# Transformer block: normalisation, rotary attention, block-quantised GELU feed-forward, residual sum

A Trainium2 kernel in raw Bass, and a series of changes to it. Each change is traced through the code, then its result is given.

Stage one normalises the tokens, transposes them into high and low `F32R` parts, block-quantises the two feed-forward weights, and writes the input plus the feed-forward result to DRAM through the two slots of `y_out`. Stage two runs attention for 32 head pairs as a software pipeline of 256 chunks of 256 query rows; step `(i, k)` handles chunk `c = i * 16 + k` and tiles `t = 2 * c` and `t + 1`. Each engine has its own instruction stream with an unrolled head, a `Fori` loop and an unrolled close, and explicit semaphores are the only link between streams. The projections and the output products share the PSUM tensor `w_ps`, which `bank_free` guards; the value products use `o_ps`, and the transposed probabilities use `t_ps`. The vector engine adds each scaled output to rows of `y`, which the sync engine stores and reloads once per batch.

## The inputs

The reference program's inputs, by name, type and shape:

~~~text
L0_attn_x: float32 [4, 1024, 256]
L0_attn_w_qkv: float32 [6144, 256]
L0_attn_w_out: float32 [256, 2048]
L0_ffn_up_kernel: float32 [256, 1024]
L0_ffn_up_bias: float32 [1024]
L0_ffn_down_kernel: float32 [1024, 256]
L0_ffn_down_bias: float32 [256]
~~~

## The kernel

This version passes the check below.

~~~python
import math
from contextlib import ExitStack
import numpy as np
import concourse.bass as bass
from concourse import mybir
F32 = mybir.dt.float32
F32R = mybir.dt.float32r
U32 = mybir.dt.uint32
ACT = mybir.ActivationFunctionType
ALU = mybir.AluOpType
AXX = mybir.AxisListType.X
BATCH, SEQ, DIM = 4, 1024, 256
HEADS, HEAD = 16, 128
FF = 1024
P = 128
TOK = BATCH * SEQ
TILES = TOK // P
BT = SEQ // P
CT = DIM // P
FT = FF // P
BLOCK = 32
SCALE = 1.0 / math.sqrt(HEAD)
EPS = 1e-5
HALF = SEQ // 2
PAIRS = BATCH * HEADS // 2
PAIRS_PER_SEQ = HEADS // 2
CHUNK = 2 * P
WCOLS = 6 * HEAD
def stage_one(nc, d):
    with ExitStack() as ctx:
        def sb(name, shape, dt=F32):
            return ctx.enter_context(nc.sbuf_tensor(name, shape, dt))
        def sem(name):
            return ctx.enter_context(nc.semaphore(name))
        ident = sb("ident1", [P, P])
        x_all = sb("x_all", [P, TILES, DIM])
        xn = sb("xn", [P, BT, DIM])
        square = sb("square", [P, DIM])
        neg_mean = sb("neg_mean", [P, TILES])
        sum_sq = sb("sum_sq", [P, TILES])
        var = sb("var", [P, TILES])
        rstd0 = sb("rstd0", [P, TILES])
        rstd = sb("rstd", [P, TILES])
        newton = sb("newton", [P, TILES])
        minus_half = sb("minus_half", [P, TILES])
        xnt_hi = sb("xnt_hi", [P, CT, TOK], F32R)
        xnt_lo = sb("xnt_lo", [P, CT, TOK], F32R)
        w_rows = [sb("up_rows", [P, FT * DIM]), sb("down_rows", [P, CT * FF])]
        w_abs = sb("w_abs", [P, 2048])
        w_acc = sb("w_acc", [P, 2048])
        amax = sb("amax", [P, 2048 // BLOCK])
        scale_half = sb("scale_half", [P, 2048 // BLOCK])
        inv_scale = sb("inv_scale", [P, 2048 // BLOCK])
        up_w = sb("up_w", [P, CT, FF], F32R)
        down_w = sb("down_w", [P, FT, DIM], F32R)
        up_bias = sb("up_bias", [P, FT])
        down_bias = sb("down_bias", [P, DIM])
        g_full = sb("g_full", [P, 2, HALF])
        g_hi = sb("g_hi", [P, 4, HALF], F32R)
        g_lo = sb("g_lo", [P, 4, HALF], F32R)
        y_out = sb("y_out", [P, 2, 4, DIM])
        bank = [ctx.enter_context(nc.psum_tensor(f"bankA{i}", [P, 512], F32)) for i in range(2)]
        y_ps = ctx.enter_context(nc.psum_tensor("y_ps", [P, 4, 512], F32))
        x_loaded = [sem(f"x_loaded{b}") for b in range(BATCH)]
        small_loaded = sem("small_loaded")
        rows_loaded = [sem("up_rows_loaded"), sem("down_rows_loaded")]
        mean_ready = sem("mean_ready")
        squares_ready = sem("squares_ready")
        var_ready = sem("var_ready")
        guess_ready = sem("guess_ready")
        half_ready = sem("half_ready")
        xn_ready = sem("xn_ready")
        xt_ready = sem("xt_ready")
        xt_hi_ready = sem("xt_hi_ready")
        xt_lo_ready = sem("xt_lo_ready")
        xb_ready = sem("xb_ready")
        vchain = sem("vchain")
        quant_ready = sem("quant_ready")
        wt_ready = sem("wt_ready")
        wt_copied = sem("wt_copied")
        up_ready = sem("up_ready")
        gelu_ready = sem("gelu_ready")
        g_hi_ready = sem("g_hi_ready")
        g_lo_ready = sem("g_lo_ready")
        down_ready = sem("down_ready")
        y_ready = sem("y_ready")
        y_stored = [sem(f"y_stored{s}") for s in range(2)]
        xt_stored = sem("xt_stored")
        block = ctx.enter_context(nc.Block())
        GROUPS = TOK // HALF
        @block.sync
        def _(sp):
            for b in range(BATCH):
                sp.dma_start(x_all[:, b * BT:(b + 1) * BT, :], d["x"][b]).then_inc(x_loaded[b], 16)
                if b == 0:
                    sp.dma_start(ident[:, :], d["ident"]).then_inc(small_loaded, 16)
                    sp.dma_start(up_bias[:, :], d["up_bias"]).then_inc(small_loaded, 16)
                    sp.dma_start(down_bias[:, :], d["down_bias"].to_broadcast([P, DIM])).then_inc(small_loaded, 16)
            for n, name in enumerate(("up_rows", "down_rows")):
                sp.dma_start(w_rows[n][:, :], d[name]).then_inc(rows_loaded[n], 16)
            for b in range(BATCH):
                sp.wait_ge(xt_lo_ready, 4 * (b + 1))
                cols = slice(b * SEQ, (b + 1) * SEQ)
                sp.dma_start(d["xnt"][0, :, :, cols], xnt_hi[:, :, cols].bitcast(F32)).then_inc(xt_stored, 16)
                sp.dma_start(d["xnt"][1, :, :, cols], xnt_lo[:, :, cols].bitcast(F32)).then_inc(xt_stored, 16)
            with sp.Fori(0, GROUPS // 2) as g2:
                for s in range(2):
                    sp.wait_ge(y_ready, g2 * 2 + s + 1)
                    sp.dma_start(d["y"][:, bass.ds(g2 * 8 + 4 * s, 4), :], y_out[:, s, :, :]).then_inc(y_stored[s], 16)
            for s in range(2):
                sp.wait_ge(y_stored[s], 16 * (GROUPS // 2))
            sp.wait_ge(xt_stored, 32 * BATCH)
        @block.gpsimd
        def _(pool):
            nc.gpsimd.memset(minus_half[:, :], -0.5).then_inc(half_ready, 1)
            pool.wait_ge(half_ready, 1)
            for b in range(BATCH):
                t = slice(b * BT, (b + 1) * BT)
                pool.wait_ge(var_ready, b + 1)
                nc.gpsimd.tensor_tensor(rstd0[:, t], var[:, t], minus_half[:, t], ALU.pow).then_inc(guess_ready, 1)
            pool.wait_ge(small_loaded, 48)
            for b in range(BATCH):
                pool.wait_ge(xn_ready, b + 1)
                for t in range(b * BT, (b + 1) * BT):
                    nc.gpsimd.tensor_tensor(x_all[:, t, :], x_all[:, t, :], down_bias[:, :], ALU.add).then_inc(xb_ready, 1)
        @block.scalar
        def _(act):
            for b in range(BATCH):
                act.wait_ge(mean_ready, b + 1)
                for t in range(b * BT, (b + 1) * BT):
                    nc.scalar.activation(square[:, :], x_all[:, t, :], ACT.Square, bias=neg_mean[:, t:t + 1],
                                         accum_out=sum_sq[:, t:t + 1]).then_inc(squares_ready, 1)
                    act.wait_ge(squares_ready, t + 1)
                for n in range(4):
                    act.wait_ge(xt_ready, 4 * b + n + 1)
                    c, h = n // 2, n % 2
                    cols = slice(b * SEQ + h * HALF, b * SEQ + (h + 1) * HALF)
                    nc.scalar.activation(xnt_hi[:, c, cols], bank[n % 2][:, :], ACT.Copy).then_inc(xt_hi_ready, 1)
            for n in range(8):
                act.wait_ge(wt_ready, n + 1)
                if n < 4:
                    dst = up_w[:, n // 2, (n % 2) * 512:(n % 2 + 1) * 512]
                else:
                    dst = down_w[:, 2 * (n - 4):2 * (n - 4) + 2, :].rearrange("p a b -> p (a b)")
                nc.scalar.activation(dst, bank[n % 2][:, :], ACT.Copy).then_inc(wt_copied, 1)
            def gelu(g, f):
                act.wait_ge(up_ready, g * FT + f + 1)
                if f >= 2:
                    act.wait_ge(g_lo_ready, g * FT + (f - 1))
                else:
                    act.wait_ge(g_lo_ready, g * FT + (f - 1) + 0) if not isinstance(g, int) else None
                nc.scalar.activation(g_full[:, f % 2, :], bank[f % 2][:, :], ACT.Gelu_apprx_tanh,
                                     bias=up_bias[:, f:f + 1]).then_inc(gelu_ready, 1)
            for f in range(FT):
                gelu(0, f)
            with act.Fori(1, GROUPS) as g:
                for f in range(FT):
                    gelu(g, f)
        @block.vector
        def _(dve):
            chain = [0]
            def link(ins):
                chain[0] += 1
                ins.then_inc(vchain, 1)
                dve.wait_ge(vchain, chain[0])
            def statistics(b):
                t = slice(b * BT, (b + 1) * BT)
                dve.wait_ge(x_loaded[b], 16)
                link(nc.vector.tensor_reduce(neg_mean[:, t], x_all[:, t, :], AXX, ALU.add))
                nc.vector.tensor_scalar(neg_mean[:, t], neg_mean[:, t], -1.0 / DIM, None,
                                        ALU.mult).then_inc(mean_ready, 1)
            def normalise(b):
                t = slice(b * BT, (b + 1) * BT)
                dve.wait_ge(squares_ready, (b + 1) * BT)
                nc.vector.tensor_scalar(var[:, t], sum_sq[:, t], 1.0 / DIM, EPS, ALU.mult, ALU.add).then_inc(var_ready, 1)
                dve.wait_ge(guess_ready, b + 1)
                link(nc.vector.tensor_tensor(newton[:, t], rstd0[:, t], rstd0[:, t], ALU.mult))
                link(nc.vector.tensor_tensor(newton[:, t], newton[:, t], var[:, t], ALU.mult))
                link(nc.vector.tensor_scalar(newton[:, t], newton[:, t], -0.5, 1.5, ALU.mult, ALU.add))
                link(nc.vector.tensor_tensor(rstd[:, t], rstd0[:, t], newton[:, t], ALU.mult))
                if b >= 1:
                    dve.wait_ge(xt_ready, 4 * b)
                for i in range(BT):
                    n = b * BT + i
                    last = nc.vector.tensor_scalar(xn[:, i, :], x_all[:, n, :], neg_mean[:, n:n + 1],
                                                   rstd[:, n:n + 1], ALU.add, ALU.mult)
                last.then_inc(xn_ready, 1)
            def low_parts(b):
                for n in range(4):
                    dve.wait_ge(xt_hi_ready, 4 * b + n + 1)
                    c, h = n // 2, n % 2
                    cols = slice(b * SEQ + h * HALF, b * SEQ + (h + 1) * HALF)
                    nc.vector.tensor_tensor(xnt_lo[:, c, cols], bank[n % 2][:, :], xnt_hi[:, c, cols].bitcast(F32),
                                            ALU.subtract).then_inc(xt_lo_ready, 1)
            def quantise(n):
                rows = w_rows[n]
                blocks = lambda a: a[:, :].rearrange("p (a b) -> p a b", b=BLOCK)
                wide = lambda a: a[:, :].rearrange("p (a o) -> p a o", o=1).to_broadcast([P, 2048 // BLOCK, BLOCK])
                dve.wait_ge(rows_loaded[n], 16)
                nc.vector.tensor_scalar(w_abs[:, :].bitcast(U32), rows[:, :].bitcast(U32), 0x7FFFFFFF, None,
                                        ALU.bitwise_and).then_inc(vchain, 1)
                chain[0] += 1
                link(nc.vector.tensor_reduce(amax[:, :], blocks(rows), AXX, ALU.max, apply_absolute_value=True))
                link(nc.vector.tensor_scalar(amax[:, :], amax[:, :], 1e-30, None, ALU.max))
                link(nc.vector.tensor_scalar(amax[:, :].bitcast(U32), amax[:, :].bitcast(U32), 0x7F800000, None,
                                             ALU.bitwise_and))
                link(nc.vector.tensor_scalar(scale_half[:, :], amax[:, :], 0.125, None, ALU.mult))
                link(nc.vector.reciprocal(inv_scale[:, :], amax[:, :]))
                link(nc.vector.tensor_scalar(inv_scale[:, :], inv_scale[:, :], 4.0, None, ALU.mult))
                link(nc.vector.tensor_tensor(blocks(w_abs), blocks(w_abs), wide(inv_scale), ALU.mult))
                link(nc.vector.tensor_scalar(w_acc[:, :], w_abs[:, :], 5.0, 2.0, ALU.is_ge, ALU.mult))
                for mid in (3.5, 2.5):
                    link(nc.vector.scalar_tensor_tensor(w_acc[:, :], w_abs[:, :], mid, w_acc[:, :], ALU.is_ge, ALU.add))
                link(nc.vector.tensor_scalar(w_acc[:, :], w_acc[:, :], 2.0, None, ALU.mult))
                for mid in (1.75, 1.25, 0.75, 0.25):
                    link(nc.vector.scalar_tensor_tensor(w_acc[:, :], w_abs[:, :], mid, w_acc[:, :], ALU.is_ge, ALU.add))
                link(nc.vector.tensor_tensor(blocks(w_acc), blocks(w_acc), wide(scale_half), ALU.mult))
                nc.vector.tensor_scalar(rows[:, :].bitcast(U32), rows[:, :].bitcast(U32), 0x80000000, None,
                                        ALU.bitwise_and).then_inc(vchain, 1)
                chain[0] += 1
                dve.wait_ge(vchain, chain[0])
                nc.vector.tensor_tensor(rows[:, :].bitcast(U32), rows[:, :].bitcast(U32), w_acc[:, :].bitcast(U32),
                                        ALU.bitwise_or).then_inc(quant_ready, 1)
                dve.wait_ge(quant_ready, n + 1)
            statistics(0)
            for b in range(BATCH):
                if b + 1 < BATCH:
                    statistics(b + 1)
                normalise(b)
                low_parts(b)
            quantise(0)
            quantise(1)
            def split_gelu(g, f):
                dve.wait_ge(gelu_ready, g * FT + f + 1)
                if f >= 4 or not isinstance(g, int):
                    dve.wait_ge(down_ready, g * FT + f - 3)
                nc.vector.tensor_copy(g_hi[:, f % 4, :], g_full[:, f % 2, :]).then_inc(g_hi_ready, 1)
                dve.wait_ge(g_hi_ready, g * FT + f + 1)
                nc.vector.tensor_tensor(g_lo[:, f % 4, :], g_full[:, f % 2, :], g_hi[:, f % 4, :].bitcast(F32),
                                        ALU.subtract).then_inc(g_lo_ready, 1)
            def sum_rows(g, s, g2):
                dve.wait_ge(down_ready, g * FT + FT)
                if g2 is not None:
                    dve.wait_ge(y_stored[s], g2 * 16)
                t = 4 * g
                nc.vector.tensor_tensor(y_out[:, s, :, :], y_ps[:, :, 0:DIM], x_all[:, bass.ds(t, 4), :],
                                        ALU.add).then_inc(y_ready, 1)
            dve.wait_ge(xb_ready, TILES)
            for g in range(2):
                for f in range(FT):
                    split_gelu(g, f)
                sum_rows(g, g, None)
            with dve.Fori(1, GROUPS // 2) as g2:
                for s in range(2):
                    g = g2 * 2 + s
                    for f in range(FT):
                        split_gelu(g, f)
                    sum_rows(g, s, g2)
        @block.tensor
        def _(pe):
            pe.wait_ge(small_loaded, 48)
            for b in range(BATCH):
                pe.wait_ge(xn_ready, b + 1)
                for n in range(4):
                    c, h = n // 2, n % 2
                    if 4 * b + n >= 2:
                        pe.wait_ge(xt_lo_ready, 4 * b + n - 1)
                    for i in range(4):
                        last = nc.tensor.transpose(bank[n % 2][:, i * P:(i + 1) * P],
                                                   xn[:, 4 * h + i, c * P:(c + 1) * P], ident[:, :])
                    last.then_inc(xt_ready, 1)
            pe.wait_ge(xt_lo_ready, 4 * BATCH)
            for n in range(8):
                k = n // 4
                pe.wait_ge(quant_ready, k + 1)
                if n >= 2:
                    pe.wait_ge(wt_copied, n - 1)
                for i in range(4):
                    if k == 0:
                        col = (4 * (n % 2) + i) * DIM + (n // 2) * P
                    else:
                        col = (i % 2) * FF + (2 * (n - 4) + i // 2) * P
                    last = nc.tensor.transpose(bank[n % 2][:, i * P:(i + 1) * P], w_rows[k][:, col:col + P], ident[:, :])
                last.then_inc(wt_ready, 1)
            pe.wait_ge(wt_copied, 8)
            def up(g, f, first):
                if not first:
                    pe.wait_ge(gelu_ready, g * FT + f - 1)
                for n in range(2 * CT):
                    c, part = n // 2, (xnt_hi, xnt_lo)[n % 2]
                    last = nc.tensor.matmul(bank[f % 2][:, :], up_w[:, c, f * P:(f + 1) * P],
                                            part[:, c, bass.ds(g * HALF, HALF)], start=(n == 0), stop=(n == 2 * CT - 1))
                last.then_inc(up_ready, 1)
            def down(g, f, first):
                pe.wait_ge(g_lo_ready, g * FT + f + 1)
                if f == 0 and not first:
                    pe.wait_ge(y_ready, g)
                for t in range(4):
                    for n, part in enumerate((g_hi, g_lo)):
                        last = nc.tensor.matmul(y_ps[:, t, 0:DIM], part[:, f % 4, t * P:(t + 1) * P], down_w[:, f, :],
                                                start=(f == 0 and n == 0), stop=(f == FT - 1 and n == 1))
                last.then_inc(down_ready, 1)
            up(0, 0, True)
            up(0, 1, True)
            for f in range(FT):
                up(f // 6, (f + 2) % FT, False)
                down(0, f, True)
            with pe.Fori(1, GROUPS - 1) as g:
                for f in range(FT):
                    up(g + f // 6, (f + 2) % FT, False)
                    down(g, f, False)
            for f in range(FT):
                if f + 2 < FT:
                    up(GROUPS - 1, f + 2, False)
                down(GROUPS - 1, f, False)
def stage_two(nc, d):
    with ExitStack() as ctx:
        def sb(name, shape, dt=F32):
            return ctx.enter_context(nc.sbuf_tensor(name, shape, dt))
        def sem(name):
            return ctx.enter_context(nc.semaphore(name))
        def pb(name, shape):
            return ctx.enter_context(nc.psum_tensor(name, shape, F32))
        ident = sb("ident2", [P, P])
        cos = sb("cos", [P, SEQ])
        sin = sb("sin", [P, SEQ])
        x_hi = sb("x_hi", [P, CT, SEQ], F32R)
        x_lo = sb("x_lo", [P, CT, SEQ], F32R)
        w_raw = sb("w_raw", [P, CT, WCOLS])
        w_hi = sb("w_hi", [P, CT, WCOLS], F32R)
        w_lo = sb("w_lo", [P, CT, WCOLS], F32R)
        wo_raw = sb("wo_raw", [P, 2, DIM])
        wo_hi = sb("wo_hi", [P, 2, DIM], F32R)
        wo_lo = sb("wo_lo", [P, 2, DIM], F32R)
        qk_hi = sb("qk_hi", [P, 2, 2, SEQ], F32R)
        qk_lo = sb("qk_lo", [P, 2, 2, SEQ], F32R)
        v_hi = sb("v_hi", [P, 2, BT, 2 * HEAD], F32R)
        v_lo = sb("v_lo", [P, 2, BT, 2 * HEAD], F32R)
        rope_a = sb("rope_a", [P, 2, HALF])
        rope_b = sb("rope_b", [P, 2, HALF])
        probs = sb("probs", [P, 4, SEQ])
        pt_hi = sb("pt_hi", [P, 2, BT, CHUNK], F32R)
        pt_lo = sb("pt_lo", [P, 2, BT, CHUNK], F32R)
        o_hi = sb("o_hi", [P, 2, CHUNK], F32R)
        o_lo = sb("o_lo", [P, 2, CHUNK], F32R)
        y = sb("y", [P, BT, DIM])
        neg_max = sb("neg_max", [P, 16])
        row_sum = sb("row_sum", [P, 16])
        inv_sum = sb("inv_sum", [P, 16])
        s_ps = [pb(f"s_ps{i}", [P, SEQ]) for i in range(2)]
        t_ps = [pb(f"t_ps{i}", [P, 4, P]) for i in range(2)]
        o_ps = pb("o_ps", [P, 512])
        w_ps = pb("w_ps", [P, 512])
        const_loaded = sem("const_loaded")
        x_loaded = sem("xt_loaded")
        PARTS = {"qk0": slice(0, 256), "qk1": slice(256, 512), "v": slice(512, 768)}
        w_loaded = {k: sem(f"w_loaded_{k}") for k in PARTS}
        w_hi_ready = {k: sem(f"w_hi_{k}") for k in PARTS}
        w_lo_ready = {k: sem(f"w_lo_{k}") for k in PARTS}
        wo_loaded = [sem(f"wo_loaded{i}") for i in range(2)]
        wo_hi_ready = [sem(f"wo_hi{i}") for i in range(2)]
        wo_lo_ready = [sem(f"wo_lo{i}") for i in range(2)]
        proj_ready = sem("proj_ready")
        rope_in = sem("rope_in")
        rope_step = sem("rope_step")
        qk_ready = sem("qk_ready")
        v_hi_ready = sem("v_hi_ready")
        v_lo_ready = sem("v_lo_ready")
        scores_ready = sem("scores_ready")
        max_ready = sem("max_ready")
        probs_ready = sem("probs_ready")
        pt_ready = sem("pt_ready")
        pt_hi_ready = sem("pt_hi_ready")
        pt_lo_ready = sem("pt_lo_ready")
        o_ready = sem("o_ready")
        o_hi_ready = sem("o_hi_ready")
        o_lo_ready = sem("o_lo_ready")
        inv_ready = sem("inv_ready")
        out_ready = sem("out_ready")
        y_added = sem("y_added")
        y_loaded = [sem(f"y_loaded{c}") for c in range(4)]
        y_stored = sem("y_stored2")
        block = ctx.enter_context(nc.Block())
        GROUPS = {(3, 0): (0, "qk0", 0), (3, 1): (1, "qk0", 1), (4, 0): (2, "qk0", 2), (4, 1): (3, "v", 0),
                  (5, 0): (4, "qk0", 3), (5, 1): (5, "v", 1), (6, 0): (6, "v", 2), (6, 1): (7, "v", 3),
                  (7, 0): (8, "qk1", 0), (7, 1): (9, "qk1", 1), (0, 0): (10, "qk1", 2), (1, 0): (11, "qk1", 3)}
        def group_at(k, slot, last):
            g = GROUPS.get((k % 8, slot))
            if g is None:
                return None
            ahead = k // 8 + (1 if k % 8 >= 3 else 0)
            if last and ahead > 1:
                return None
            return (*g, ahead)
        def qk_number(part, n):
            return n + (4 if part == "qk1" else 0)
        PEELED = 4
        def steps(eng, step):
            for k in range(PEELED):
                step(0, k, True, False)
            with eng.Fori(0, PAIRS // 2 - 1) as i:
                for k in range(PEELED, PEELED + 16):
                    if k < 16:
                        step(i, k, False, False)
                    else:
                        step(i + 1, k - 16, False, False)
            for k in range(PEELED, 18):
                step(PAIRS // 2 - 1, k, False, True)
        @block.sync
        def _(sp):
            def load_part(p, pw, part, first=False):
                if not first:
                    sp.wait_ge(w_lo_ready[part], p)
                    sp.wait_ge(w_hi_ready[part], p)
                sp.dma_start(w_raw[:, :, PARTS[part]], d["w_qkv"][pw][:, :, PARTS[part]]).then_inc(w_loaded[part], 16)
            def load_wo(p, pw, h, first=False):
                if not first:
                    sp.wait_ge(wo_lo_ready[h], p)
                    sp.wait_ge(wo_hi_ready[h], p)
                sp.dma_start(wo_raw[:, h, :], d["w_out"][pw][:, h, :]).then_inc(wo_loaded[h], 16)
            def load_x(b):
                cols = slice(b * SEQ, (b + 1) * SEQ) if isinstance(b, int) else bass.ds(b * SEQ, SEQ)
                sp.dma_start(x_hi[:, :, :].bitcast(F32), d["xnt"][0][:, :, cols]).then_inc(x_loaded, 16)
                sp.dma_start(x_lo[:, :, :].bitcast(F32), d["xnt"][1][:, :, cols]).then_inc(x_loaded, 16)
            def load_y(b, c):
                sp.dma_start(y[:, 2 * c:2 * c + 2, :], d["y"][:, bass.ds(b * BT + 2 * c, 2), :]).then_inc(y_loaded[c], 16)
            def store_y(b, c):
                sp.wait_ge(y_added, b * 64 + 61 + c)
                sp.dma_start(d["out"][:, bass.ds(b * BT + 2 * c, 2), :], y[:, 2 * c:2 * c + 2, :]).then_inc(y_stored, 16)
            for part in PARTS:
                load_part(0, 0, part, True)
            load_x(0)
            for name, dst in (("cos", cos), ("sin", sin), ("ident", ident)):
                sp.dma_start(dst[:, :], d[name]).then_inc(const_loaded, 16)
            load_wo(0, 0, 0, True)
            load_wo(0, 0, 1, True)
            for c in range(4):
                load_y(0, c)
            def pair(b, j):
                p = b * PAIRS_PER_SEQ + j
                load_part(p, j, "qk0")
                load_part(p, j, "v")
                load_part(p, j, "qk1")
                load_wo(p, j, 0)
                if j == 0:
                    sp.wait_ge(proj_ready, b * 96)
                    load_x(b)
                if j == 1 and not isinstance(b, int):
                    for c in range(4):
                        store_y(b - 1, c)
                        sp.wait_ge(y_stored, (b - 1) * 64 + 16 * (c + 1))
                        load_y(b, c)
                load_wo(p, j, 1)
            for j in range(1, PAIRS_PER_SEQ):
                pair(0, j)
            with sp.Fori(1, BATCH) as b:
                for j in range(PAIRS_PER_SEQ):
                    pair(b, j)
            for c in range(4):
                store_y(BATCH - 1, c)
            sp.wait_ge(y_stored, 64 * BATCH)
        @block.gpsimd
        def _(pool):
            def w_low(p, part, first=False):
                cols = PARTS[part]
                pool.wait_ge(w_hi_ready[part], p + 1)
                nc.gpsimd.tensor_tensor(w_lo[:, :, cols], w_raw[:, :, cols], w_hi[:, :, cols].bitcast(F32),
                                        ALU.subtract).then_inc(w_lo_ready[part], 1)
            def wo_low(p, h):
                pool.wait_ge(wo_hi_ready[h], p + 1)
                nc.gpsimd.tensor_tensor(wo_lo[:, h, :], wo_raw[:, h, :], wo_hi[:, h, :].bitcast(F32),
                                        ALU.subtract).then_inc(wo_lo_ready[h], 1)
            def rotate(p, part, n):
                m = qk_number(part, n)
                g = p * 8 + m
                slot, kind, half = m % 2, 1 - n // 2, n % 2
                cols = slice(half * HALF, (half + 1) * HALF)
                head = 0 if part == "qk0" else 1
                a, b = rope_a[:, slot, :], rope_b[:, slot, :]
                hi, lo = qk_hi[:, head, kind, cols], qk_lo[:, head, kind, cols]
                pool.wait_ge(rope_in, g + 1)
                nc.gpsimd.tensor_tensor(a, a, cos[:, cols], ALU.mult).then_inc(rope_step, 1)
                nc.gpsimd.tensor_tensor(b, b, sin[:, cols], ALU.mult).then_inc(rope_step, 1)
                pool.wait_ge(rope_step, g * 4 + 2)
                nc.gpsimd.tensor_tensor(hi, a, b, ALU.add).then_inc(rope_step, 1)
                pool.wait_ge(rope_step, g * 4 + 3)
                nc.gpsimd.tensor_tensor(a, a, b, ALU.add).then_inc(rope_step, 1)
                pool.wait_ge(rope_step, g * 4 + 4)
                nc.gpsimd.tensor_tensor(lo, a, hi.bitcast(F32), ALU.subtract).then_inc(qk_ready, 1)
            pool.wait_ge(const_loaded, 48)
            for part in PARTS:
                w_low(0, part)
            for n in range(4):
                rotate(0, "qk0", n)
            wo_low(0, 0)
            rotate(0, "qk1", 0)
            rotate(0, "qk1", 1)
            def step(i, k, first, last):
                k8 = k % 8
                more = not (last and k >= 8)
                p = i * 2 + k // 8
                if k8 == 0 and more:
                    w_low(p + 1, "qk0")
                    w_low(p + 1, "v")
                if k8 == 3:
                    wo_low(p, 1)
                if k8 == 4 and more:
                    w_low(p + 1, "qk1")
                if k8 == 6 and more:
                    wo_low(p + 1, 0)
                for slot in (0, 1):
                    g = group_at(k, slot, last)
                    if g and g[1] != "v":
                        rotate(i * 2 + g[3], g[1], g[2])
            steps(pool, lambda i, k, first, last: None if k >= 16 else step(i, k, first, last))
        @block.scalar
        def _(act):
            def w_high(p, part, first=False):
                cols = PARTS[part]
                act.wait_ge(w_loaded[part], (p + 1) * 16)
                if not first:
                    act.wait_ge(proj_ready, p * 12 - (0 if part == "qk1" else 4))
                nc.scalar.activation(w_hi[:, :, cols], w_raw[:, :, cols], ACT.Copy).then_inc(w_hi_ready[part], 1)
            def wo_high(p, h, first=False):
                act.wait_ge(wo_loaded[h], (p + 1) * 16)
                if not first:
                    act.wait_ge(out_ready, p * 8 - (4 if h == 0 else 0))
                nc.scalar.activation(wo_hi[:, h, :], wo_raw[:, h, :], ACT.Copy).then_inc(wo_hi_ready[h], 1)
            def take_group(p, place, part, n, first=False):
                act.wait_ge(proj_ready, p * 12 + place + 1)
                if part == "v":
                    nc.scalar.activation(v_hi[:, take_group.parity, 2 * n:2 * n + 2, :],
                                         w_ps[:, :].rearrange("p (a b) -> p a b", a=2), ACT.Copy).then_inc(v_hi_ready, 1)
                    return
                m = qk_number(part, n)
                if not (first and m < 2):
                    act.wait_ge(qk_ready, p * 8 + m - 1)
                scale = SCALE if n // 2 == 1 else 1.0
                a, b = rope_a[:, m % 2, :], rope_b[:, m % 2, :]
                h = HEAD // 2
                nc.scalar.activation(a, w_ps[:, :], ACT.Copy, scale=scale)
                nc.scalar.activation(b[0:h], w_ps[h:P, :], ACT.Copy, scale=scale)
                nc.scalar.activation(b[h:P], w_ps[0:h, :], ACT.Copy, scale=scale).then_inc(rope_in, 1)
            def exponentials(t, k2):
                act.wait_ge(max_ready, t + 1)
                nc.scalar.activation(probs[:, k2 % 4, :], s_ps[k2 % 2][:, :], ACT.Exp, bias=neg_max[:, k2 % 16:k2 % 16 + 1],
                                     accum_out=row_sum[:, k2 % 16:k2 % 16 + 1]).then_inc(probs_ready, 1)
            def high_tile(t, k2):
                for h in range(2):
                    act.wait_ge(pt_ready, t * 2 + h + 1)
                    nc.scalar.activation(pt_hi[:, (k2 // 2) % 2, 4 * h:4 * h + 4, (k2 % 2) * P:(k2 % 2 + 1) * P],
                                         t_ps[h][:, :, :], ACT.Copy).then_inc(pt_hi_ready, 1)
            def high_out(c, slot):
                act.wait_ge(o_ready, c + 1)
                nc.scalar.activation(o_hi[:, slot, :], o_ps[:, 0:CHUNK], ACT.Copy).then_inc(o_hi_ready, 1)
            for part in PARTS:
                w_high(0, part, True)
            take_group.parity = 0
            for place, part, n in sorted(GROUPS.values())[:10]:
                take_group(0, place, part, n, True)
            wo_high(0, 0, True)
            exponentials(0, 0)
            exponentials(1, 1)
            def step(i, k, first, last):
                c = i * 16 + k
                t = c * 2
                p = i * 2 + k // 8
                more = not (last and k >= 8)
                tail = last and k >= 16
                if k % 8 == 0 and more and not tail:
                    w_high(p + 1, "qk0")
                    w_high(p + 1, "v")
                if k % 8 == 3:
                    wo_high(p, 1, first or (isinstance(p, int) and p == 0))
                if k % 8 == 4 and more:
                    w_high(p + 1, "qk1")
                if k % 8 == 6 and more:
                    wo_high(p + 1, 0)
                if not (first and k == 0):
                    g = group_at((k - 1) % 16, 1, last) if k > 0 else group_at(15, 1, False)
                    if tail:
                        g = None
                    if g:
                        ahead = g[3] - (2 if k == 0 else 0)
                        take_group.parity = g[3] % 2
                        take_group(i * 2 + ahead, *g[:3])
                if not (first and k < 2):
                    high_out(c - 2, k % 2)
                if tail:
                    return
                high_tile(t, 2 * k)
                if not (last and k == 15):
                    exponentials(t + 2, 2 * k + 2)
                g = group_at(k, 0, last)
                if g:
                    take_group.parity = g[3] % 2
                    take_group(i * 2 + g[3], *g[:3])
                high_tile(t + 1, 2 * k + 1)
                if not (last and k == 15):
                    exponentials(t + 3, 2 * k + 3)
            steps(act, step)
        @block.vector
        def _(dve):
            def v_low(p, n, parity):
                dve.wait_ge(v_hi_ready, p * 4 + n + 1)
                hi = v_hi[:, parity, 2 * n:2 * n + 2, :]
                nc.vector.tensor_tensor(v_lo[:, parity, 2 * n:2 * n + 2, :],
                                        w_ps[:, :].rearrange("p (a b) -> p a b", a=2), hi.bitcast(F32),
                                        ALU.subtract).then_inc(v_lo_ready, 1)
            def row_max(t, k2):
                dve.wait_ge(scores_ready, t + 1)
                nc.vector.tensor_reduce(neg_max[:, k2 % 16:k2 % 16 + 1], s_ps[k2 % 2][:, :], AXX, ALU.max,
                                        negate=True).then_inc(max_ready, 1)
            def low_tile(t, k2):
                for h in range(2):
                    dve.wait_ge(pt_hi_ready, t * 2 + h + 1)
                    at = (slice(None), (k2 // 2) % 2, slice(4 * h, 4 * h + 4), slice((k2 % 2) * P, (k2 % 2 + 1) * P))
                    nc.vector.tensor_tensor(pt_lo[at], t_ps[h][:, :, :], pt_hi[at].bitcast(F32),
                                            ALU.subtract).then_inc(pt_lo_ready, 1)
            def invert(c, k2):
                dve.wait_ge(probs_ready, c * 2 + 2)
                at = slice(k2 % 16, k2 % 16 + 2)
                nc.vector.reciprocal(inv_sum[:, at], row_sum[:, at]).then_inc(inv_ready, 1)
            def low_out(c, slot):
                dve.wait_ge(o_hi_ready, c + 1)
                nc.vector.tensor_tensor(o_lo[:, slot, :], o_ps[:, 0:CHUNK], o_hi[:, slot, :].bitcast(F32),
                                        ALU.subtract).then_inc(o_lo_ready, 1)
            def add_out(c, k, b):
                dve.wait_ge(out_ready, c + 1)
                dve.wait_ge(inv_ready, c + 1)
                dve.wait_ge(y_loaded[k % 4], (b + 1) * 16)
                for n in range(2):
                    col = (2 * k + n) % 16
                    rows = y[:, 2 * (k % 4) + n, :]
                    last = nc.vector.scalar_tensor_tensor(rows, w_ps[:, n * DIM:(n + 1) * DIM], inv_sum[:, col:col + 1],
                                                          rows, ALU.mult, ALU.add)
                last.then_inc(y_added, 1)
            for n in range(4):
                v_low(0, n, 0)
            row_max(0, 0)
            row_max(1, 1)
            def step(i, k, first, last):
                c = i * 16 + k
                t = c * 2
                tail = last and k >= 16
                has_out = not (first and k < 2)
                if has_out:
                    invert(c - 2, 2 * k - 4)
                g = group_at((k - 1) % 16, 1, last) if k > 0 and not tail else None
                if g and g[1] == "v":
                    v_low(i * 2 + g[3], g[2], g[3] % 2)
                if has_out:
                    low_out(c - 2, k % 2)
                if not tail:
                    low_tile(t, 2 * k)
                    if not (last and k == 15):
                        row_max(t + 2, 2 * k + 2)
                    g = group_at(k, 0, last)
                    if g and g[1] == "v":
                        v_low(i * 2 + g[3], g[2], g[3] % 2)
                    low_tile(t + 1, 2 * k + 1)
                    if not (last and k == 15):
                        row_max(t + 3, 2 * k + 3)
                if has_out:
                    b = (i // 4) if k >= 2 else ((i - 1) // 4)
                    add_out(c - 2, (k - 2) % 16, b)
            steps(dve, step)
        @block.tensor
        def _(pe):
            THREE = lambda hi, lo: ((hi[0], hi[1]), (hi[0], lo[1]), (lo[0], hi[1]))
            def chain(out, terms, inc=None):
                for n, (w, m) in enumerate(terms):
                    ins = nc.tensor.matmul(out, w, m, start=(n == 0), stop=(n == len(terms) - 1))
                if inc is not None:
                    ins.then_inc(inc, 1)
            def project(p, place, part, n, parity):
                if part == "v":
                    for t in range(2):
                        tok = slice((2 * n + t) * P, (2 * n + t + 1) * P)
                        cols = PARTS["v"]
                        chain(w_ps[:, t * 256:(t + 1) * 256],
                              [term for c in range(CT) for term in
                               ((x_hi[:, c, tok], w_hi[:, c, cols]), (x_hi[:, c, tok], w_lo[:, c, cols]),
                                (x_lo[:, c, tok], w_hi[:, c, cols]))],
                              proj_ready if t == 1 else None)
                    return
                kind, half = 1 - n // 2, n % 2
                col = PARTS[part].start + kind * HEAD
                cols, tok = slice(col, col + HEAD), slice(half * HALF, (half + 1) * HALF)
                chain(w_ps[:, :],
                      [term for c in range(CT) for term in
                       ((w_hi[:, c, cols], x_hi[:, c, tok]), (w_hi[:, c, cols], x_lo[:, c, tok]),
                        (w_lo[:, c, cols], x_hi[:, c, tok]))], proj_ready)
            def bank_free(i, k, slot):
                c = i * 16 + k
                before = [(k, s) for s in range(slot)][::-1] + [(k - 1, s) for s in (2, 1, 0)] + [(k - 2, s) for s in (2, 1)]
                for kk, s in before:
                    if s == 1 and bank_free.first and kk < 2:
                        continue
                    if s == 1:
                        pe.wait_ge(y_added, c - (k - kk) - 1)
                        return
                    g = group_at(kk % 16, s // 2, bank_free.last and kk >= 0)
                    if g:
                        ahead = g[3] - (2 if kk < 0 else 0)
                        if g[1] == "v":
                            pe.wait_ge(v_lo_ready, (i * 2 + ahead) * 4 + g[2] + 1)
                        else:
                            pe.wait_ge(rope_in, (i * 2 + ahead) * 8 + qk_number(g[1], g[2]) + 1)
                        return
            def scores(t, k2, head, p, first_tile):
                if first_tile:
                    pe.wait_ge(qk_ready, p * 8 + 4 * (head + 1))
                tile = (k2 % 8) * P
                q_hi, q_lo = qk_hi[:, head, 0, tile:tile + P], qk_lo[:, head, 0, tile:tile + P]
                for h in range(2):
                    keys = slice(h * HALF, (h + 1) * HALF)
                    k_hi, k_lo = qk_hi[:, head, 1, keys], qk_lo[:, head, 1, keys]
                    chain(s_ps[k2 % 2][:, keys], ((q_hi, k_hi), (q_hi, k_lo), (q_lo, k_hi)),
                          scores_ready if h == 1 else None)
            def turn(t, k2, first):
                pe.wait_ge(probs_ready, t + 1)
                for h in range(2):
                    if not first:
                        pe.wait_ge(pt_lo_ready, t * 2 + h - 1)
                    for j in range(4):
                        kt = 4 * h + j
                        ins = nc.tensor.transpose(t_ps[h][:, j, :], probs[:, k2 % 4, kt * P:(kt + 1) * P], ident[:, :])
                    ins.then_inc(pt_ready, 1)
            def values(c, k, p, first):
                pe.wait_ge(pt_lo_ready, c * 4 + 4)
                if not first:
                    pe.wait_ge(o_lo_ready, c)
                if k % 8 == 0:
                    pe.wait_ge(v_lo_ready, p * 4 + 4)
                parity, head, slot = (k // 8) % 2, (k // 4) % 2, k % 2
                cols = slice(head * HEAD, (head + 1) * HEAD)
                chain(o_ps[:, 0:CHUNK],
                      [term for kt in range(BT) for term in
                       ((v_hi[:, parity, kt, cols], pt_hi[:, slot, kt, :]), (v_hi[:, parity, kt, cols], pt_lo[:, slot, kt, :]),
                        (v_lo[:, parity, kt, cols], pt_hi[:, slot, kt, :]))], o_ready)
            def output(c, k, p):
                head, slot = (k // 4) % 2, k % 2
                pe.wait_ge(o_lo_ready, c + 1)
                if k % 4 == 0:
                    pe.wait_ge(wo_lo_ready[head], p + 1)
                for n in range(2):
                    rows = slice(n * P, (n + 1) * P)
                    chain(w_ps[:, n * DIM:(n + 1) * DIM],
                          ((o_hi[:, slot, rows], wo_hi[:, head, :]), (o_hi[:, slot, rows], wo_lo[:, head, :]),
                           (o_lo[:, slot, rows], wo_hi[:, head, :])), out_ready if n == 1 else None)
            pe.wait_ge(x_loaded, 32)
            pe.wait_ge(const_loaded, 48)
            order = sorted(GROUPS.values())[:10]
            for place, part, n in order:
                pe.wait_ge(w_lo_ready[part], 1)
                if place:
                    _, last_part, last_n = order[place - 1]
                    if last_part == "v":
                        pe.wait_ge(v_lo_ready, last_n + 1)
                    else:
                        pe.wait_ge(rope_in, qk_number(last_part, last_n) + 1)
                project(0, place, part, n, 0)
            scores(0, 0, 0, 0, True)
            scores(1, 1, 0, 0, False)
            def step(i, k, first, last):
                c = i * 16 + k
                t = c * 2
                tail = last and k >= 16
                bank_free.first, bank_free.last = first, last
                def next_scores(n):
                    if last and k == 15:
                        return
                    k2 = 2 * k + 2 + n
                    scores(t + 2 + n, k2, (k2 // 8) % 2, i * 2 + k2 // 16, k2 % 8 == 0)
                def group(slot):
                    g = group_at(k, slot, last)
                    if not g:
                        return
                    place, part, n, ahead = g
                    pn = i * 2 + ahead
                    if not (first and k == 0 and slot == 0):
                        bank_free(i, k, 2 * slot)
                    else:
                        pe.wait_ge(rope_in, 6)
                    if n == 0:
                        pe.wait_ge(w_lo_ready[part], pn + 1)
                    if place == 0:
                        b = i // 4 if ahead == 1 else (i + 1) // 4
                        pe.wait_ge(x_loaded, (b + 1) * 32)
                    project(pn, place, part, n, ahead % 2)
                if not tail:
                    turn(t, 2 * k, first and k == 0)
                    next_scores(0)
                    group(0)
                    turn(t + 1, 2 * k + 1, False)
                    next_scores(1)
                if not (first and k < 2):
                    bank_free(i, k, 1)
                    output(c - 2, (k - 2) % 16, i * 2 + (k - 2) // 8)
                if not (first and k == 0) and not (last and k == 17):
                    values(c - 1, (k - 1) % 16, i * 2 + (k - 1) // 8, first and k == 1)
                if not tail:
                    group(1)
            steps(pe, step)
def _rope_tables():
    inv = (np.float32(1.0) / np.power(np.float32(10000.0), np.arange(0, HEAD, 2, dtype=np.float32) / np.float32(HEAD))).astype(np.float32)
    angle = (np.arange(SEQ, dtype=np.float32)[None, :] * inv[:, None]).astype(np.float32)
    cos, sin = np.cos(angle.astype(np.float64)), np.sin(angle.astype(np.float64))
    return np.concatenate([cos, cos]).astype(np.float32), np.concatenate([-sin, sin]).astype(np.float32)
def build(nc, ins, outs):
    d = dict(ins)
    d["xnt"] = nc.dram_tensor("xnt_parts", [2, P, CT, TOK], F32, kind="Internal").ap()
    d["y"] = nc.dram_tensor("x_plus_ffn", [P, TILES, DIM], F32, kind="Internal").ap()
    d["out"] = outs["out"].rearrange("(t p) c -> p t c", p=P)
    d["x"] = [ins["x"][b * SEQ:(b + 1) * SEQ, :].rearrange("(t p) c -> p t c", p=P) for b in range(BATCH)]
    stage_one(nc, d)
    stage_two(nc, d)
def kernel(L0_attn_x, L0_attn_w_qkv, L0_attn_w_out, L0_ffn_up_kernel, L0_ffn_up_bias, L0_ffn_down_kernel, L0_ffn_down_bias):
    import concourse.bacc as bacc
    from concourse.bass_utils import run_bass_kernel_spmd
    A = np.ascontiguousarray
    cos, sin = _rope_tables()
    w = np.asarray(L0_attn_w_qkv).reshape(3, HEADS // 2, 2, HEAD, CT, P)
    cols = [w[0, :, 0], w[1, :, 0], w[0, :, 1], w[1, :, 1], w[2, :, 0], w[2, :, 1]]
    w_qkv = np.concatenate(cols, axis=1).transpose(0, 3, 2, 1)
    w_out = np.asarray(L0_attn_w_out).reshape(DIM, HEADS // 2, 2, HEAD).transpose(1, 3, 2, 0)
    arrays = {
        "x": A(np.asarray(L0_attn_x).reshape(TOK, DIM)),
        "w_qkv": A(w_qkv),
        "w_out": A(w_out),
        "up_rows": A(np.asarray(L0_ffn_up_kernel).T.reshape(FT, P, DIM).transpose(1, 0, 2).reshape(P, FT * DIM)),
        "down_rows": A(np.asarray(L0_ffn_down_kernel).T.reshape(CT, P, FF).transpose(1, 0, 2).reshape(P, CT * FF)),
        "up_bias": A(np.asarray(L0_ffn_up_bias).reshape(FT, P).T),
        "down_bias": A(np.asarray(L0_ffn_down_bias).reshape(1, DIM)),
        "cos": cos, "sin": sin, "ident": np.eye(P, dtype=np.float32),
    }
    nc = bacc.Bacc("TRN2", target_bir_lowering=False, num_devices=1)
    ins = {n: nc.dram_tensor(f"in_{n}", a.shape, mybir.dt.from_np(a.dtype), kind="ExternalInput").ap() for n, a in arrays.items()}
    outs = {"out": nc.dram_tensor("out_dram", (TOK, DIM), F32, kind="ExternalOutput").ap()}
    build(nc, ins, outs)
    r = run_bass_kernel_spmd(nc, [{f"in_{n}": a for n, a in arrays.items()}], core_ids=[0])
    return r.results[0]["out_dram"].reshape(BATCH, SEQ, DIM)
~~~

## The check

Each version is built for the chip and then run in the instruction-level simulator with its race detector on. The run must end, and the outputs must be finite and agree with the reference within bounds. A version can fail by a data race (a PSUM bank conflict among them), a semaphore race, a deadlock, NaN or inf, wrong values, a read of memory that it has not written, or a refusal by the build. The simulator fills memory that was never written with NaN and refuses most reads of bytes that still belong to an earlier tile.

## Change 1, to the kernel above

~~~diff
--- before.py
+++ after.py
@@ -629,6 +629,7 @@
                 dve.wait_ge(out_ready, c + 1)
                 dve.wait_ge(inv_ready, c + 1)
                 dve.wait_ge(y_loaded[k % 4], (b + 1) * 16)
+                dve.wait_ge(y_added, c)
                 for n in range(2):
                     col = (2 * k + n) % 16
                     rows = y[:, 2 * (k % 4) + n, :]
@@ -694,6 +695,8 @@
             def bank_free(i, k, slot):
                 c = i * 16 + k
                 before = [(k, s) for s in range(slot)][::-1] + [(k - 1, s) for s in (2, 1, 0)] + [(k - 2, s) for s in (2, 1)]
+                if k == 2 and slot == 1:
+                    pe.wait_ge(rope_in, i * 16 + 8)
                 for kk, s in before:
                     if s == 1 and bank_free.first and kk < 2:
                         continue
~~~

The change adds a `y_added` wait to `add_out` and a `rope_in` wait to `bank_free` for `k == 2`, `slot == 1`. Two things are to be checked: whether `rope_in` reaches `i * 16 + 8` without depending on work the tensor engine issues after that wait, and whether `y_added` reaches `c` from earlier `add_out` calls alone.

`rope_in` gains 1 on the last copy of each `qk` group in `take_group`, eight per pair, so `i * 16 + 8` means that pair `2 * i` is complete. Its eighth group is `(1, 0): (11, "qk1", 3)`, which the tensor engine issues in step 1. Only the line ahead of `output` calls `bank_free` with slot 1; `group` passes 0 or 2. With `i` equal to 0, step 2 is peeled, entry `(1, 1)` is skipped because `first` is true, and entry `(1, 0)` asks for 8 anyway. For a later `i`, step 1 already called `bank_free(i, 1, 1)` ahead of its `output`, whose first entry `(1, 0)` asks for `(i * 2) * 8 + 7 + 1`. The new line therefore repeats a threshold that the same engine must pass in any case, and needs no later matmul.

`y_added` gains 1 on the `last` instruction of each `add_out`. The call for chunk `c` stands behind the calls for chunks 0 to `c - 1` in the vector queue, which is `c` increments. Its own increment follows its wait, and chunk 0 asks for 0, so earlier calls alone satisfy every value.

Verdict: it passes the check.

Result: the version passed the check.

## Change 2, on top of change 1

~~~diff
--- before.py
+++ after.py
@@ -84,7 +84,7 @@
         g_lo_ready = sem("g_lo_ready")
         down_ready = sem("down_ready")
         y_ready = sem("y_ready")
-        y_stored = [sem(f"y_stored{s}") for s in range(2)]
+        y_stored = sem("y_stored")
         xt_stored = sem("xt_stored")
         block = ctx.enter_context(nc.Block())
         GROUPS = TOK // HALF
@@ -106,9 +106,8 @@
             with sp.Fori(0, GROUPS // 2) as g2:
                 for s in range(2):
                     sp.wait_ge(y_ready, g2 * 2 + s + 1)
-                    sp.dma_start(d["y"][:, bass.ds(g2 * 8 + 4 * s, 4), :], y_out[:, s, :, :]).then_inc(y_stored[s], 16)
-            for s in range(2):
-                sp.wait_ge(y_stored[s], 16 * (GROUPS // 2))
+                    sp.dma_start(d["y"][:, bass.ds(g2 * 8 + 4 * s, 4), :], y_out[:, s, :, :]).then_inc(y_stored, 16)
+            sp.wait_ge(y_stored, 16 * GROUPS)
             sp.wait_ge(xt_stored, 32 * BATCH)
         @block.gpsimd
         def _(pool):
@@ -238,10 +237,10 @@
                 dve.wait_ge(g_hi_ready, g * FT + f + 1)
                 nc.vector.tensor_tensor(g_lo[:, f % 4, :], g_full[:, f % 2, :], g_hi[:, f % 4, :].bitcast(F32),
                                         ALU.subtract).then_inc(g_lo_ready, 1)
-            def sum_rows(g, s, g2):
+            def sum_rows(g, s, first):
                 dve.wait_ge(down_ready, g * FT + FT)
-                if g2 is not None:
-                    dve.wait_ge(y_stored[s], g2 * 16)
+                if not first:
+                    dve.wait_ge(y_stored, (g - 1) * 16)
                 t = 4 * g
                 nc.vector.tensor_tensor(y_out[:, s, :, :], y_ps[:, :, 0:DIM], x_all[:, bass.ds(t, 4), :],
                                         ALU.add).then_inc(y_ready, 1)
@@ -249,13 +248,13 @@
             for g in range(2):
                 for f in range(FT):
                     split_gelu(g, f)
-                sum_rows(g, g, None)
+                sum_rows(g, g, True)
             with dve.Fori(1, GROUPS // 2) as g2:
                 for s in range(2):
                     g = g2 * 2 + s
                     for f in range(FT):
                         split_gelu(g, f)
-                    sum_rows(g, s, g2)
+                    sum_rows(g, s, False)
         @block.tensor
         def _(pe):
             pe.wait_ge(small_loaded, 48)
@@ -394,17 +393,16 @@
             return (*g, ahead)
         def qk_number(part, n):
             return n + (4 if part == "qk1" else 0)
-        PEELED = 4
         def steps(eng, step):
-            for k in range(PEELED):
+            for k in (0, 1):
                 step(0, k, True, False)
             with eng.Fori(0, PAIRS // 2 - 1) as i:
-                for k in range(PEELED, PEELED + 16):
+                for k in range(2, 18):
                     if k < 16:
                         step(i, k, False, False)
                     else:
                         step(i + 1, k - 16, False, False)
-            for k in range(PEELED, 18):
+            for k in range(2, 18):
                 step(PAIRS // 2 - 1, k, False, True)
         @block.sync
         def _(sp):
@@ -512,7 +510,13 @@
                     g = group_at(k, slot, last)
                     if g and g[1] != "v":
                         rotate(i * 2 + g[3], g[1], g[2])
-            steps(pool, lambda i, k, first, last: None if k >= 16 else step(i, k, first, last))
+            for k in (0, 1):
+                step(0, k, True, False)
+            with pool.Fori(0, PAIRS // 2 - 1) as i:
+                for k in range(2, 18):
+                    step(i if k < 16 else i + 1, k % 16, False, False)
+            for k in range(2, 16):
+                step(PAIRS // 2 - 1, k, False, True)
         @block.scalar
         def _(act):
             def w_high(p, part, first=False):
~~~

The change merges the two stage-one `y_stored` semaphores into one, peels two steps instead of four, and writes the gpsimd loop out separately. Two things are to be checked: whether `y_stored` at `(g - 1) * 16` proves that the store from `y_out` slot `s` has finished, and whether `bank_free` at `k == 2` protects `w_ps` in the loop's first pass.

The store of group 0 reads `y_out` slot 0 and the store of group 1 reads slot 1. The sync engine issues them at `y_ready` 1 and 2 and waits for no store in between, so both can be in flight. Each now adds 16 to the one `y_stored`. In the vector loop's first pass `g` is 2 and `s` is 0, so `dve.wait_ge(y_stored, (g - 1) * 16)` asks for 16 before slot 0 is overwritten. The Trainium skill, page "DMA: Bandwidth & Descriptors", says that the engines of a transfer post their +1 independently and that two transfers in flight on one semaphore fill each other's count. Sixteen can thus consist of increments from both stores, and it does not prove that slot 0 has been read.

At `k == 2` with `i` equal to 0, `bank_free` asks for `rope_in` at 8, which covers place 11, the last user of `w_ps`. Steps 0 and 1 issue no `output`, so the following `y_added` value of 0 is enough there. The merged `y_stored` remains: its wait at 16 has two suppliers.

Verdict: it fails with a semaphore race.

Result: the version failed with a semaphore race.

~~~text
SemaphoreRace: DVE (I-7683) waits for semaphore $127 y_stored >= 16, which can be met by SP (I-89) (incremented it to 16) and also by SP (I-99) (incremented it to 32): on hardware the wait may pass after either.
~~~

## Change 3, on top of change 1

~~~diff
--- before.py
+++ after.py
@@ -394,17 +394,16 @@
             return (*g, ahead)
         def qk_number(part, n):
             return n + (4 if part == "qk1" else 0)
-        PEELED = 4
         def steps(eng, step):
-            for k in range(PEELED):
+            for k in (0, 1):
                 step(0, k, True, False)
             with eng.Fori(0, PAIRS // 2 - 1) as i:
-                for k in range(PEELED, PEELED + 16):
+                for k in range(2, 18):
                     if k < 16:
                         step(i, k, False, False)
                     else:
                         step(i + 1, k - 16, False, False)
-            for k in range(PEELED, 18):
+            for k in range(2, 18):
                 step(PAIRS // 2 - 1, k, False, True)
         @block.sync
         def _(sp):
@@ -512,7 +511,13 @@
                     g = group_at(k, slot, last)
                     if g and g[1] != "v":
                         rotate(i * 2 + g[3], g[1], g[2])
-            steps(pool, lambda i, k, first, last: None if k >= 16 else step(i, k, first, last))
+            for k in (0, 1):
+                step(0, k, True, False)
+            with pool.Fori(0, PAIRS // 2 - 1) as i:
+                for k in range(2, 18):
+                    step(i if k < 16 else i + 1, k % 16, False, False)
+            for k in range(2, 16):
+                step(PAIRS // 2 - 1, k, False, True)
         @block.scalar
         def _(act):
             def w_high(p, part, first=False):
~~~

The change peels two steps instead of four before the stage-two loop and writes the gpsimd engine's loop out separately. Two things are to be checked: whether `bank_free` at `k == 2` with `first` false orders `output` after the last readers of `w_ps` when `i` is 0, and whether the gpsimd loop issues each `step` once, in the order the other engines expect.

Step 2 of `i` equal to 0 now runs in the loop with `first` false. There `bank_free` asks for `rope_in` at `i * 16 + 8`, which is 8. Pair 0 has eight `qk` groups, and each adds 1 on the last of its copies out of `w_ps`; the scalar queue is strict FIFO. The eighth is place 11, issued at `(1, 0)`. `GROUPS` has no entry at `(1, 1)` or `(2, 0)`, and steps 0 and 1 issue no `output`, so place 11 is the last user. The `y_added` value that follows is 2 - 1 - 1 = 0, and nothing more is owed. In step 3, `wo_high(p, 1, ...)` gains a wait for `out_ready` at `p * 8`, which is 0 for pair 0.

The gpsimd code issues 2 steps, 15 passes of 16, and 14 closing steps: 256. In each pass `k` of 16 and 17 become steps 0 and 1 of `i + 1`, so the last pass ends at `(15, 1)` and the close starts at `(15, 2)`. The engines under `steps` cut at the same point and add tail steps 16 and 17, where the earlier lambda gave gpsimd nothing. Each step occurs once, in order.

Verdict: it passes the check.

Result: the version passed the check.

## Change 4, to the kernel above

~~~diff
--- before.py
+++ after.py
@@ -404,7 +404,7 @@
                         step(i, k, False, False)
                     else:
                         step(i + 1, k - 16, False, False)
-            for k in range(PEELED, 18):
+            for k in range(2, 18):
                 step(PAIRS // 2 - 1, k, False, True)
         @block.sync
         def _(sp):
~~~

The change starts the closing range of `steps` at 2, while the peeled part and the loop still use `PEELED = 4`. Two things are to be checked: whether every engine issues each `step` of the last `i` exactly once, and whether counts such as `scores_ready` and `pt_lo_ready` still match the values their waits compute from `c` and `t`.

The loop's last pass has `i` equal to 14, and its `k` of 16 to 19 become `step(15, 0)` to `step(15, 3)`. The closing range then opens at `step(15, 2)`. Every engine that uses `steps` issues steps 2 and 3 of `i` equal to 15 twice: `steps` makes 260 calls instead of 258.

The semaphores count on while `c` and `t` fall back: the repeats add 4 to `scores_ready` and 8 to `pt_lo_ready` beyond what `t` encodes. After the loop `o_hi_ready` has reached 242. The repeated step 2 calls `low_out(240, 0)`, which asks for 241 and reads `o_ps` at once. In the loop's step 3 the tensor engine issued `output` for chunk 241 and then `values` for chunk 242, whose 24 matmuls write `o_ps`. The vector engine's newest news from it is `out_ready` at 242, taken in `add_out(241, ...)`, which precedes those matmuls.

Nothing orders that read against the write. The Trainium skill, page "PSUM — Partial Sum Buffer", says that two engines on one bank and quadrant collide without arbitration.

Verdict: it fails with a data race.

Result: the version failed with a data race.

~~~text
PsumBankConflict: PSUM bank conflict (core 0): DVE READ(o_ps) and the earlier PE WRITE(o_ps) both use PSUM bank 6, partitions 0-31, and nothing orders them: the earlier instruction is PE instruction #17963 and engine DVE is only synchronized with PE instructions through #17950. Two engines may not access one 2048-byte PSUM bank within the same 32-partition quadrant at the same time, reads included and whether or not their bytes overlap (here partitions 0-127 on PE and 0-127 on DVE): the bank is one single-ported RAM per partition and the hardware does not arbitrate. On trn2 the NEFF runs to completion and NRT reports TRAINIUM_NC_ERROR_TYPE_PSUM_COLLISION (NRT_EXEC_COMPLETED_WITH_ERR, code 1004), a colliding read can return corrupted data and a colliding Activation or DVE write is mostly dropped; measured for every pairing of a PE write, an Activation read or write and a DVE read or write in one block, clean across quadrants and across banks. Order the two with a semaphore wait, or put them on different banks. (neuron-cc's scheduler fences such pairs, in a pass concourse does not run; Tile serializes the accesses to each PSUM bank.)
[cut]
~~~

## Change 5, on top of change 3

~~~diff
--- before.py
+++ after.py
@@ -804,7 +804,8 @@
                     turn(t + 1, 2 * k + 1, False)
                     next_scores(1)
                 if not (first and k < 2):
-                    bank_free(i, k, 1)
+                    if not (first and k == 2):
+                        bank_free(i, k, 1)
                     output(c - 2, (k - 2) % 16, i * 2 + (k - 2) // 8)
                 if not (first and k == 0) and not (last and k == 17):
                     values(c - 1, (k - 1) % 16, i * 2 + (k - 1) // 8, first and k == 1)
@@ -818,7 +819,7 @@
     return np.concatenate([cos, cos]).astype(np.float32), np.concatenate([-sin, sin]).astype(np.float32)
 def build(nc, ins, outs):
     d = dict(ins)
-    d["xnt"] = nc.dram_tensor("xnt_parts", [2, P, CT, TOK], F32, kind="Internal").ap()
+    d["xnt"] = nc.dram_tensor("xnt_parts", [2, P, CT, TOK], F32R, kind="Internal").ap()
     d["y"] = nc.dram_tensor("x_plus_ffn", [P, TILES, DIM], F32, kind="Internal").ap()
     d["out"] = outs["out"].rearrange("(t p) c -> p t c", p=P)
     d["x"] = [ins["x"][b * SEQ:(b + 1) * SEQ, :].rearrange("(t p) c -> p t c", p=P) for b in range(BATCH)]
~~~

The change skips `bank_free(i, k, 1)` before `output` when `first` and `k == 2`, and declares the DRAM tensor `xnt_parts` as `F32R`. Two things are to be checked: whether `output` at `k == 2` still follows the last reads of `w_ps`, and whether the sync-engine DMAs between `d["xnt"]` and its `bitcast(F32)` partners have dtypes that queue can carry.

In the version it starts from, `step` receives `first` as true only in `for k in (0, 1)`. The condition `first and k == 2` is never true, so `bank_free(i, k, 1)` still runs before every `output`. At step 2 of `i` equal to 0 it asks for `rope_in` at 8, which covers the copies of place 11, the last user of `w_ps`. That place holds.

`xnt_parts` is now `F32R`. In `stage_one` the sync engine issues `sp.dma_start(d["xnt"][0, :, :, cols], xnt_hi[:, :, cols].bitcast(F32))`. The source is viewed as `F32` and the destination is `F32R`, so the dtypes differ; the `xnt_lo` store has the same mismatch. The Trainium skill, page "DMA: Bandwidth & Descriptors", says that differing dtypes make a transfer a cast, that a float32r destination always casts, and that only GpSimd may issue one, a rule enforced at build time. The sync queue is a hardware-generated one. `build` calls `stage_one` before `stage_two`, so the `xnt_hi` store for `b` equal to 0 is the first line to break the rule, and the kernel cannot be built.

Verdict: the build refuses it.

Result: the version was refused by the build.

~~~text
ValueError: only gpsimd can initiate dmas that cast (dtypes that differ, or float32r to float32r), but attempted to cast in_=AP(tensor=SBTensorHandle(name='xnt_hi', shape=VecI64([128, 2, 4096]), dtype=dt.float32, base_partition=0, manual_sbuf_range=None, manual_base_name=None, donated_from=None), offset=0, ap=[[8192, 128], [4096, 2], [1, 1024]], const_val=None, runtime_checks=(), dep_tracking_offset=None) to out=AP(tensor=DRamTensorHandle(name='xnt_parts', shape=VecI64([2, 128, 2, 4096]), dtype=dt.float32r, base_partition=0, manual_sbuf_range=None, manual_base_name=None, donated_from=None), offset=0, ap=[[8192, 128], [4096, 2], [1, 1024]], const_val=None, runtime_checks=(), dep_tracking_offset=None)
  line 850, in kernel: build(nc, ins, outs)
  line 826, in build: stage_one(nc, d)
  line 91, in stage_one: @block.sync
[cut]
~~~

## Change 6, on top of change 3

~~~diff
--- before.py
+++ after.py
@@ -255,7 +255,7 @@
                     g = g2 * 2 + s
                     for f in range(FT):
                         split_gelu(g, f)
-                    sum_rows(g, s, g2)
+                    sum_rows(g, s, False)
         @block.tensor
         def _(pe):
             pe.wait_ge(small_loaded, 48)
~~~

The change passes `False` instead of `g2` as the third argument of `sum_rows` inside the vector engine's stage-one loop. Two things are to be checked: whether the wait on `y_stored[s]` holds `sum_rows` until the earlier store from `y_out` slot `s` has finished, and whether `down_ready` and `y_ready` keep `y_ps` ordered between `sum_rows` and `down`.

Inside `sum_rows` the test is `if g2 is not None:`. `False` is not `None`, so the wait is issued, but its value is `False * 16`, which is 0. The loop's first call has `g` equal to 2 and `s` equal to 0, and it writes `y_out` slot 0. That slot was filled for group 0, and the sync engine started its store once `y_ready` reached 1. The store's completion shows as 16 on `y_stored[0]`. The vector engine's other waits on the way, `gelu_ready`, `g_hi_ready` and `down_ready` at 24, come from compute engines and say nothing about the transfer. A wait for 0 passes with the store still reading, so the new sums can land in slot 0 under it, and the DRAM rows of group 0 can receive values of group 2.

For `y_ps`, `down_ready` gains 8 per group and `sum_rows` asks for `g * FT + FT`, so it reads after all eight `down` calls. The next group's `down` at `f == 0` asks for `y_ready` at `g`. That buffer is ordered both ways, which leaves the write of `y_out` as the unprotected access.

Verdict: it fails with a data race.

Result: the version failed with a data race.

~~~text
RaceCondition: Single-core race (core 0)
WRITE(y_out) without proper synchronization with prior op READ(y_out) that updates y_stored0 to 16, but this WRITE only waited on y_stored0 >= 0. The prior op is SDMA packets on HWDGE queue of SP (qSPDynamicHW) engines 0,1,2,3,4,5,6,7,8,9,10,11,12,13,14,15 (#17 on engine 0).
Prior Instruction I-89 :  SP DMACopy out=[dt.float32@x_plus_ffn_set:R[SP_tmp_87][[8192, 128], [1, 1024]], R64[SP_bcreg1_lo:SP_bcreg1_hi]] in=[dt.float32@y_out_set:[[2048, 128], [1, 1024]], R64[SP_bcreg1_lo:SP_bcreg1_hi]] queue=qSPDynamicHW mode=Copy oob_is_err=True cce_op=AluOpType.bypass single_packet=False ant_dge_precooked=True  update:S[y_stored0]+=16
[cut]
~~~

## Change 7, on top of change 3

~~~diff
--- before.py
+++ after.py
@@ -394,16 +394,17 @@
             return (*g, ahead)
         def qk_number(part, n):
             return n + (4 if part == "qk1" else 0)
+        PEELED = 4
         def steps(eng, step):
-            for k in (0, 1):
+            for k in range(PEELED):
                 step(0, k, True, False)
             with eng.Fori(0, PAIRS // 2 - 1) as i:
-                for k in range(2, 18):
+                for k in range(PEELED, PEELED + 16):
                     if k < 16:
                         step(i, k, False, False)
                     else:
                         step(i + 1, k - 16, False, False)
-            for k in range(2, 18):
+            for k in range(PEELED, 18):
                 step(PAIRS // 2 - 1, k, False, True)
         @block.sync
         def _(sp):
@@ -634,7 +635,6 @@
                 dve.wait_ge(out_ready, c + 1)
                 dve.wait_ge(inv_ready, c + 1)
                 dve.wait_ge(y_loaded[k % 4], (b + 1) * 16)
-                dve.wait_ge(y_added, c)
                 for n in range(2):
                     col = (2 * k + n) % 16
                     rows = y[:, 2 * (k % 4) + n, :]
~~~

The change restores `PEELED = 4` in `steps`, keeps the separate two-step gpsimd loop, and removes the `y_added` wait from `add_out`. Two things are to be checked: whether successive `add_out` updates of the same `y` rows stay ordered without that wait, and whether the gpsimd loop produces the same sequence of `step` calls as `steps` gives the other engines.

`add_out` updates rows `2 * (k % 4) + n` of `y`, so chunks four apart share rows. Each call for chunk X waits for `out_ready` at X + 1, which `output` gives. All outputs pass through `w_ps`, and for X from 1 to 253 the tensor engine asks for `y_added` at X between `output` X - 1 and `output` X. A slot-1 group of the earlier step asks at entry `(k - 1, 1)`; failing that, a slot-0 group of the present step does; with neither, `output` does. The term `c - (k - kk) - 1` equals X in each case. In tail steps 16 and 17 the first entries, `(16, 0)` and `(17, 0)`, find a group, so `bank_free` asks for `rope_in` alone, but the request at 253 stands ahead of `output` 254 and 255 and covers adds 250 and 251. So `out_ready` at X + 1 already proves that add X - 4 has finished, and shared rows stay ordered.

The gpsimd code issues 2 + 15 × 16 + 14 = 256 steps, from `(0, 0)` to `(15, 15)`. `steps` issues 4 + 240 + 14 = 258: the same 256, then tail steps 16 and 17, which hold no gpsimd work. The cut differs, but the gpsimd `step` never reads `first`, and `last` changes `more` only from `k` of 8 and `group_at` only where `ahead` exceeds 1, from `k` of 11. Steps 2 and 3 come out alike.

Verdict: it passes the check.

Result: the version passed the check.
